# A change to a kernel

A Trainium2 kernel in raw Bass. Each change is traced through the code before it is run; then its result is given, and at the end why.

## The inputs

The reference program's inputs, by name, type and shape:

~~~text
x: float32 [32, 112, 256]
ctx_1024: float32 [32, 375, 256]
L0_attn_norm_w: float32 [256]
L0_attn_norm_b: float32 [256]
L0_attn_qkv_w: float32 [768, 256]
L0_attn_qkv_b: float32 [768]
L0_attn_proj_w: float32 [256, 256]
L0_attn_proj_b: float32 [256]
L0_xattn_w_cq: float32 [256]
L0_xattn_b_cq: float32 []
L0_xattn_w_c: float32 [256]
L0_xattn_b_c: float32 []
L0_xattn_w_q: float32 [256]
L0_xattn_b_q: float32 []
L0_xattn_W_l: float32 [256, 1024]
L0_xattn_b_l: float32 [256]
L0_ffn_gate_w: float32 [8, 256]
L0_ffn_correction_bias: float32 [8]
L0_ffn_Wg: float32 [8, 256, 128]
L0_ffn_Wu: float32 [8, 256, 128]
L0_ffn_Wd: float32 [8, 128, 256]
L0_ffn_Wg_s: float32 [256, 128]
L0_ffn_Wu_s: float32 [256, 128]
L0_ffn_Wd_s: float32 [128, 256]
~~~

## The kernel

This version passes the check below. Parts that the changes do not touch are left out, as marked.

~~~python
from contextlib import ExitStack
import numpy as np
import concourse.bass as bass
from concourse import mybir
F32 = mybir.dt.float32
F32R = mybir.dt.float32r
ALU = mybir.AluOpType
ACT = mybir.ActivationFunctionType
AX = mybir.AxisListType.X
P = 128
STREAMS = 4
LN_EPS = 1e-5
NEXP = 8
# ... lines 14 to 17 left out
def is_first(g):
    return isinstance(g, int) and g == 0
def f32(ap):
    return ap.bitcast(F32)
def decoder_layer(nc, x, ctx, ctx_t, norm_w, norm_b, qkv_wt, qk_b, v_b, proj_wt, proj_b, w_cq, b_cq, w_c, b_c,
                  w_q, b_q, wl_t, b_l, gate_t, corr, wg, wu, wd, wg_s, wu_s, wd_s, ident_in, tri8_in,
                  tri4_in, diag_in, out):
    B, L, D = x.shape
    S = ctx.shape[1]
    KB = D // P
    I = wg.shape[2]
# ... lines 29 to 46 left out
    with outer:
        bank = [outer.enter_context(nc.psum_tensor(f"bank{n}", [P, 512], F32)) for n in range(8)]
        ident = outer.enter_context(nc.sbuf_tensor("ident", [P, P], F32))
        held = outer.enter_context(nc.sbuf_tensor("held", [P, 1], F32))
        x2_st = outer.enter_context(nc.semaphore("x2_stored"))
        def osb(name, shape, dt=F32):
            return outer.enter_context(nc.sbuf_tensor(name, shape, dt))
        def osem(name):
            return outer.enter_context(nc.semaphore(name))
# ... lines 56 to 64 left out
        gate_f = osb("gate_f", [P, KB, NEXP])
        gate = osb("gate", [P, KB, 2 * NEXP], F32R)
# ... lines 67 to 74 left out
        gate_in, gate_hi_ok, gate_ok = osem("gate_in"), osem("gate_hi"), osem("gate_ready")
# ... lines 76 to 82 left out
        wqkv_hi, wqkv_lo = osb("wqkv_hi", [P, KB, 3 * D], F32R), osb("wqkv_lo", [P, KB, 3 * D], F32R)
# ... lines 84 to 132 left out
        def moments3(dve, g):
            dve.wait_ge(x2n_in, 16 * (g + 1))
            if not is_first(g):
                dve.wait_ge(r3_ok, g)
            for t in range(T):
                dve.bn_stats(st3[:, t, :], x2n[:, t, :]).then_inc(st3_ok, 1)
            dve.wait_ge(st3_ok, T * (g + 1))
            dve.tensor_copy(held[:, 0:1], mhalf2[:, 0:1])
            for t in range(T):
                dve.bn_aggr(mv3[:, t, :], st3[:, t, :]).then_inc(mv3_ok, 1)
# ... lines 143 to 160 left out
        def copy_logits(act, g, b):
            act.wait_ge(lg_mm, g + 1)
            act.activation(lgt[:, :], b[0:2 * NEXP, :], ACT.Copy).then_inc(lgt_ok, 1)
# ... lines 164 to 173 left out
        def exp_logits(act, g):
            act.wait_ge(lg_ok, g + 1)
            act.activation(den[:, :, :], lg[:, :, :], ACT.Exp, scale=-1.0).then_inc(eneg_ok, 1)
        def copy_cw(act, g, b):
# ... lines 178 to 180 left out
            act.activation(cwt[:, :], b[0:NEXP, :], ACT.Copy).then_inc(cwt_ok, 1)
        def sum_logits(dve, g):
            dve.wait_ge(t_lg, g + 1)
            dve.tensor_copy(lg2[:, :, :], h_bank[1][:, 0:T * 2 * NEXP].rearrange("p (t n) -> p t n", t=T)).then_inc(lg2_ok, 1)
            dve.wait_ge(lg2_ok, g + 1)
            dve.tensor_tensor(lg[:, :, :], lg2[:, :, 0:NEXP], lg2[:, :, NEXP:2 * NEXP], ALU.add).then_inc(lg_ok, 1)
# ... lines 187 to 229 left out
        with ExitStack() as c1:
            def sb(name, shape, dt=F32):
                return c1.enter_context(nc.sbuf_tensor(name, shape, dt))
            def sem(name):
                return c1.enter_context(nc.semaphore(name))
            v_bank = bank[6:8]
            z_bank = bank[4:6]
            m_bank = bank[6]
# ... lines 238 to 240 left out
            wqkv_f = ctxf[:, 2:4, :, :].rearrange("p g b d -> p (g b d)").rearrange("p (k n) -> p k n", k=KB)
            wl_f = sb("wl_f", [P, 4 * KB, D])
            wp_hi, wp_lo = (w[:, 0:KB * D].rearrange("p (k n) -> p k n", k=KB) for w in (w2_hi, w2_lo))
# ... lines 244 to 246 left out
            nw, nb, nwq = sb("nw", [P, KB]), sb("nb", [P, KB]), sb("nwq", [P, KB])
            qk_bias = sb("qk_bias", [L, 2 * D])
            v_bias, v_bias0 = sb("v_bias", [P, KB]), sb("v_bias0", [P, KB])
# ... lines 250 to 265 left out
            qk_bias0 = x1[:, 2:4, :].rearrange("p g d -> p (g d)")
# ... lines 267 to 269 left out
            wp_f = ct[:, :, :, :].rearrange("p g k t -> p (g k t)")[:, 0:KB * D].rearrange("p (k n) -> p k n", k=KB)
            c_hi, c_lo = sb("c_hi", [P, G, KB, L], F32R), sb("c_lo", [P, G, KB, L], F32R)
            ctw = sb("ctw", [P, G, KB, L])
            nb_wide = ctw[:, 0, :, :]
# ... lines 274 to 280 left out
            mneg, msum, minv = sb("mneg", [G, 1]), sb("msum", [G, 1]), sb("minv", [G, 1])
            mexp, mrow = sb("mexp", [G, L]), sb("mrow", [G, L])
            shared_f = wl_f[:, KB:2 * KB + 1, :].rearrange("p b d -> p (b d)")
# ... lines 284 to 295 stand in the diff
            st1_ok, mv1_ok, ln1_step = sem("ln1_stats"), sem("ln1_moments"), sem("ln1_scalars")
            hh_ok, res0_ok, res_ok = sem("hh_ready"), sem("residual_scaled"), sem("residual_ready")
            t_h, h_hi_ok, h_lo_ok = sem("h_transposed"), sem("h_hi_ready"), sem("h_lo_ready")
            qk_mm, qk_ok = sem("qk_product"), sem("qk_copied")
            v_mm, v_ok = sem("v_product"), sem("v_ready")
            sc_mm, smx_ok, exp_ok, sinv_ok = sem("scores_product"), sem("scores_max"), sem("scores_exp"), sem("scores_inv_sum")
            w_hi_ok, w_lo_ok = sem("probs_hi_ready"), sem("probs_lo_ready")
            g_mm, g_ok = sem("probs_proj_product"), sem("probs_proj_copied")
            ao_mm, x1_ok, st2_ok, mv2_ok = sem("attention_out"), sem("x1_ready"), sem("ln2_stats"), sem("ln2_moments")
            r2a_ok, r2_ok, c_ok, x1b_ok = sem("ln2_var_eps"), sem("ln2_rstd"), sem("c_ready"), sem("x1_biased")
            rdot_ok = sem("row_term_ready")
            t_c, ct_ok, c_hi_ok, c_lo_ok = sem("c_transposed"), sem("ct_ready"), sem("c_hi_ready"), sem("c_lo_ready")
            ctw01_ok, ctw23_ok = sem("c_weighted_by_act"), sem("c_weighted_by_dve")
            s_mm, smx2_ok, exp2_ok, sinv2_ok = sem("similarity"), sem("sim_max"), sem("sim_exp"), sem("sim_inv_sum")
            m4_ok = sem("row_max_ready")
            t_a, at_ok = sem("a_transposed"), sem("a_columns_ready")
            c2q_mm, c2q_ok = sem("c2q_product"), sem("c2q_copied")
            t_x, x_hi_ok, x_lo_ok = sem("c2q_transposed"), sem("c2q_hi_ready"), sem("c2q_lo_ready")
            x3_ok, x3_hi_ok, x3_lo_ok = sem("c_c2q_ready"), sem("c_c2q_hi_ready"), sem("c_c2q_lo_ready")
            t_m, mneg_ok, mexp_ok, minv_ok, mrow_ok = sem("m_transposed"), sem("m_max"), sem("m_exp"), sem("m_inv_sum"), sem("b_att_rows")
            b_mm, cb_ok = sem("b_att_widened"), sem("c_times_b_att")
# ... lines 317 to 338 stand in the diff
                load_context(0, 0)
                sp.dma_start(wp_f[:, :, :], proj_wt.rearrange("(k p) n -> p k n", p=P)).then_inc(wp_in, 16)
                load_context(0, 1)
                sp.dma_start(wl_f[:, :, :], wl_t.rearrange("(k p) n -> p k n", p=P)).then_inc(wl_in, 16)
                sp.dma_start(pb_wide[:, :], proj_b.partition_broadcast(L)).then_inc(early_in, 16)
                sp.dma_start(wcq[:, :], w_cq).then_inc(early_in, 16)
                sp.dma_start(wq[:, :], w_q).then_inc(early_in, 16)
                def load_shared():
                    sp.wait_ge(wl_lo_ok, 2)
                    for half, w in enumerate((wg_s, wu_s)):
                        sp.dma_start(gate_up_weights(shared_f)[:, half, :, :], w.rearrange("(k p) n -> p k n", p=P)).then_inc(shared_in, 16)
                    sp.dma_start(shared_f[:, GU:GU + D], wd_s).then_inc(shared_in, 16)
                def load_first_experts():
                    for e in range(2):
                        for half, w in enumerate((wg, wu)):
                            sp.dma_start(gate_up_weights(w_f01[:, e, :])[:, half, :, :], w[e].rearrange("(k p) n -> p k n", p=P)).then_inc(w01_in, 16)
                        sp.dma_start(w_f01[:, e, GU:GU + D], wd[e]).then_inc(w01_in, 16)
                def group(i, last):
                    batch = sp.snap(G * i)
# ... lines 358 to 371 stand in the diff
                        sp.wait_ge(h3_ok, T)
                        sp.wait_ge(x2_st, 16 * 4)
# ... lines 374 to 385 stand in the diff
                            sp.wait_ge(c2q_mm, G * i + j + 1)
                            for half, w in enumerate((wg, wu)):
                                sp.dma_start(gate_up_weights(w_staged[j])[:, half, :, :],
# ... lines 389 to 403 stand in the diff
                sp.dma_start(bl_wide[:, :], b_l.partition_broadcast(L)).then_inc(late_in, 16)
                sp.dma_start(wc_wide[:, :], w_c.partition_broadcast(L)).then_inc(late_in, 16)
                for n, b in enumerate((b_cq, b_c, b_q)):
                    sp.dma_start(b3[:, n:n + 1], b.partition_broadcast(L)).then_inc(late_in, 16)
                sp.dma_start(gate_f[:, :, :], gate_t.rearrange("(k p) n -> p k n", p=P)).then_inc(gate_in, 16)
                sp.dma_start(corr_w[:, :], corr.partition_broadcast(P)).then_inc(wk_in, 16)
                sp.dma_start(tri8[:, :, :], tri8_in.partition_broadcast(P)).then_inc(wk_in, 16)
                sp.dma_start(tri4[:, :, :], tri4_in.partition_broadcast(P)).then_inc(wk_in, 16)
# ... lines 412 to 418 left out
            def _(pe):
                def turn_h(j):
                    pe.wait_ge(hh_ok, j + 1)
                    for k in range(KB):
                        t = pe.transpose(bank[j][:, k * L:(k + 1) * L], hh[:, j, k * P:(k + 1) * P], ident[0:L, 0:L])
                    t.then_inc(t_h, 1)
                def turn_h_pair(g, q):
                    pe.wait_ge(hh_ok, G * g + 2 * q + 2)
                    for j in (2 * q, 2 * q + 1):
                        for k in range(KB):
# ... lines 429 to 440 stand in the diff
                                         nb[:, k:k + 1], start=(k == 0), stop=(k == KB - 1))
                last.then_inc(vbias_mm, 1)
                def z_of(j):
# ... lines 444 to 456 left out
                def group(i, last_group):
                    ev = [G * i + j + 1 for j in range(G)]
                    def qk_product(j):
                        pe.wait_ge(h_lo_ok, ev[j])
                        for k in range(KB):
                            t = slice(j * L, (j + 1) * L)
                            last = mm3(pe, bank[j][0:L, :], h_hi[:, k, t], h_lo[:, k, t], wqkv_hi[:, k, 0:2 * D],
                                       wqkv_lo[:, k, 0:2 * D], k == 0, k == KB - 1)
                        last.then_inc(qk_mm, 1)
                    def gate_up_early(n, w_hi, w_lo):
                        for half, dst in enumerate((bank[n], bank[2 + n])):
# ... lines 468 to 488 left out
                    def probs_proj(j):
                        if j == 0 and is_first(i):
                            pe.wait_ge(wp_lo_ok, 1)
# ... lines 492 to 578 left out
                    if last_group:
                        pe.wait_ge(gate_ok, 1)
# ... lines 581 to 609 left out
                    pe.transpose(m_bank[0:G, 0:L], m4[:, :], ident[0:L, 0:L]).then_inc(t_m, 1)
# ... lines 611 to 621 left out
                    for j in range(G):
                        last = pe.matmul(m_bank[:, j * L:(j + 1) * L], ident[0:G, j:j + 1].to_broadcast([G, P]), mrow[:, :],
# ... lines 624 to 634 left out
                    if last_group:
# ... lines 636 to 640 left out
                        gate_up_early(1, wqkv_hi[:, 0, :], wqkv_lo[:, 0, :])
                        pe.wait_ge(af_ok, 1)
                        pe.wait_ge(w01_lo_ok, 2)
                        gate_up_early(0, wqkv_hi[:, 1, :], wqkv_lo[:, 1, :])
                        pe.wait_ge(cwt_ok, 1)
                        pe.wait_ge(cb_ok, i + 1)
# ... lines 647 to 653 stand in the diff
                group(NGRP - 1, True)
            @block.scalar
            def _(act):
                def residual(g):
                    act.wait_ge(x_in, 16 * (g + 1))
                    act.wait_ge(ln1_step, LN1_STEPS * (g + 1))
                    if not is_first(g):
                        act.wait_ge(x1_ok, G * g)
                    for j in range(G):
                        act.activation(res[:, j, :], xt[:, j, :], ACT.Identity, bias=ln1[:, 9, j:j + 1],
                                       scale=ln1[:, 7, j:j + 1]).then_inc(res0_ok, 1)
                def wz_high(g, j):
                    act.wait_ge(wz_ok, G * g + j + 1)
                    act.activation(wz_hi[:, j, :, :], wz[:, j, :, :], ACT.Copy).then_inc(wz_hi_ok, 1)
                def h_high(j):
                    act.wait_ge(t_h, j + 1)
                    act.activation(h_hi[:, :, j * L:(j + 1) * L], bank[j][:, 0:KB * L].rearrange("p (k t) -> p k t", k=KB),
                                   ACT.Copy).then_inc(h_hi_ok, 1)
                def h_high_pair(g, q):
                    act.wait_ge(t_h, G * g + 2 * q + 2)
                    act.activation(h_hi[:, :, 2 * q * L:(2 * q + 2) * L], t_bank[:, 0:2 * KB * L].rearrange("p (k t) -> p k t", k=KB),
                                   ACT.Copy).then_inc(h_hi_ok, 2)
                def group(i, last):
# ... lines 677 to 684 left out
                    def probs_high(j):
                        act.wait_ge(sinv_ok, ev[j])
                        for half in range(KB):
                            n = slice(half * D, (half + 1) * D)
                            w = act.activation(op_hi[j][:, n], bank[j][:, n], ACT.Copy, scale=sinv[:, j, half:half + 1])
# ... lines 690 to 696 left out
                    def probs_proj_copy(j):
                        act.wait_ge(g_mm, ev[j])
                        act.activation(qg[j][:, :], bank[j][:, :], ACT.Copy).then_inc(g_ok, 1)
                    def ct_copy(j):
                        act.wait_ge(t_c, ev[j])
                        act.activation(ct[:, j, :, :], bank[j][:, 0:KB * L].rearrange("p (k t) -> p k t", k=KB), ACT.Copy).then_inc(ct_ok, 1)
                    def c_weighted(j):
                        if j == 0 and is_first(i):
                            act.wait_ge(early_in, 16 * EARLY_LOADS)
                        act.wait_ge(ct_ok, ev[j])
                        for k in range(KB):
                            w = act.activation(ctw[:, j, k, :], ct[:, j, k, :], ACT.Identity, bias=wq[:, k:k + 1], scale=wcq[:, k:k + 1])
                        w.then_inc(ctw01_ok, 1)
                    def c_high():
                        act.wait_ge(ct_ok, ev[G - 1])
                        act.activation(c_hi[:, :, :, :], ct[:, :, :, :], ACT.Copy).then_inc(c_hi_ok, 1)
# ... lines 713 to 716 left out
                    def c2q_copy(j):
                        act.wait_ge(c2q_mm, ev[j])
                        act.wait_ge(sinv2_ok, ev[j])
                        act.activation(tmp[j][0:L, 0:D], bank[j][0:L, 0:D], ACT.Copy, scale=sinv2[:, j:j + 1]).then_inc(c2q_ok, 1)
                    def x_high(j):
                        act.wait_ge(t_x, ev[j])
                        act.activation(op_hi[j][:, 0:KB * L], bank[j][:, 0:KB * L], ACT.Copy).then_inc(x_hi_ok, 1)
                    def x3_high(j):
                        act.wait_ge(x3_ok, ev[j])
                        act.activation(op_hi[j][:, KB * L:2 * KB * L], tmp[j][:, D:D + KB * L], ACT.Copy).then_inc(x3_hi_ok, 1)
                    def a_columns(j):
                        act.wait_ge(t_a, ev[j])
                        act.activation(at[j], bank[j][0:SB, 0:NSB * L], ACT.Copy).then_inc(at_ok, 1)
                    def wl_high(part):
                        if part == 0:
                            act.wait_ge(wl_in, 16)
                        n = slice(part * KB, (part + 1) * KB)
                        act.activation(wl_hi[:, n, :], wl_f[:, KB + part * KB:KB + (part + 1) * KB, :], ACT.Copy).then_inc(wl_hi_ok, 1)
                    if not is_first(i):
                        wz_high(i - 1, 0)
                        wz_high(i - 1, 1)
# ... lines 738 to 746 stand in the diff
                    exps(0)
                    exps(1)
                    probs_high(0)
                    exps(2)
# ... lines 751 to 769 left out
                    if last:
                        act.wait_ge(w01_in, 96)
                        act.activation(wqkv_hi[:, 0, :], w_f01[:, 0, :], ACT.Copy).then_inc(w01_hi_ok, 1)
                    probs_proj_copy(3)
                    if last:
                        copy_logits(act, 0, h_bank[1])
                        act.activation(wqkv_hi[:, 1, :], w_f01[:, 1, :], ACT.Copy).then_inc(w01_hi_ok, 1)
# ... lines 777 to 798 left out
                    act.activation(mexp[:, :], m_bank[0:G, 0:L], ACT.Exp, bias=mneg[:, :], accum_out=msum[:, :]).then_inc(mexp_ok, 1)
# ... lines 800 to 809 left out
                    if last:
                        act.activation(silu_warm[:, :], mhalf2[:, 0:1], ACT.Silu)
                        act.wait_ge(wx_in[DONE], 48)
                        act.activation(w2_hi[:, :], w_staged[0][:, :], ACT.Copy).then_inc(e_hi_ok, 1)
# ... lines 814 to 816 left out
                        act.activation(op_hi0[:, :], af[0][:, :], ACT.Copy).then_inc(a_hi_ok, 1)
# ... lines 818 to 821 left out
                            wz_high(i, j)
                    else:
                        residual(i + 1)
# ... lines 825 to 835 stand in the diff
                group(NGRP - 1, True)
            @block.gpsimd
            def _(pool):
                def ln1_scalars(g):
# ... lines 840 to 846 left out
                    def step(ins):
                        done[0] += 1
                        ins.then_inc(ln1_step, 1)
                        if done[0] < LN1_STEPS:
                            pool.wait_ge(ln1_step, LN1_STEPS * g + done[0])
                    step(pool.tensor_tensor(row[0], var, eps[:, :], ALU.add))
                    step(pool.tensor_tensor(row[1], row[0], mhalf[:, :], ALU.pow))
                    step(pool.tensor_tensor(row[2], var, row[1], ALU.mult))
                    step(pool.tensor_tensor(row[3], row[2], row[1], ALU.mult))
                    step(pool.tensor_tensor(row[4], row[3], eps[:, :], ALU.add))
                    step(pool.tensor_tensor(row[5], row[4], mhalf[:, :], ALU.pow))
                    step(pool.tensor_tensor(row[6], row[5], row[1], ALU.mult))
                    step(pool.tensor_tensor(row[7], row[1], one[:, :], ALU.add))
                    step(pool.tensor_tensor(row[8], mean, row[1], ALU.mult))
                    step(pool.tensor_tensor(row[9], row[8], mone[:, :], ALU.mult))
# ... lines 862 to 865 left out
                def wz_low(g, j):
                    pool.wait_ge(wz_ok, G * (g + 1))
                    pool.wait_ge(wz_hi_ok, G * g + j + 1)
                    pool.tensor_tensor(wz_lo[:, j, :, :], wz[:, j, :, :], f32(wz_hi[:, j, :, :]), ALU.subtract).then_inc(wz_lo_ok, 1)
                def group(i, last):
                    ev = [G * i + j + 1 for j in range(G)]
                    if is_first(i):
                        pool.wait_ge(early_in, 16 * EARLY_LOADS)
# ... lines 874 to 879 left out
                    if last:
                        pool.wait_ge(shared_hi_ok, 1)
                        pool.tensor_tensor(shared_lo[:, 0:GU + D], shared_f[:, :], f32(shared_hi[:, 0:GU + D]), ALU.subtract).then_inc(shared_lo_ok, 1)
# ... lines 883 to 887 left out
                    def w01_low(e):
                        pool.wait_ge(w01_hi_ok, e + 1)
                        pool.tensor_tensor(wqkv_lo[:, e, :], w_f01[:, e, :], f32(wqkv_hi[:, e, :]), ALU.subtract).then_inc(w01_lo_ok, 1)
# ... lines 891 to 901 left out
                    pool.tensor_tensor(c_lo[:, :, :, :], ct[:, :, :, :], f32(c_hi[:, :, :, :]), ALU.subtract).then_inc(c_lo_ok, 1)
                    if is_first(i):
                        pool.wait_ge(late_in, 16 * LATE_LOADS)
# ... lines 905 to 909 left out
                    if last:
                        w01_low(1)
                        pool.wait_ge(e_hi_ok, 1)
                        pool.tensor_tensor(w2_lo[:, :], w_staged[0][:, :], f32(w2_hi[:, :]), ALU.subtract).then_inc(e_lo_ok, 1)
                        pool.wait_ge(sg_ok, 2)
                        pool.wait_ge(cw_in, 16)
                        pool.tensor_tensor(sg[1][:, :], sg[1][:, :], cw_wide0[:, 0, :], ALU.mult).then_inc(sgw_ok, 1)
# ... lines 917 to 923 left out
            def _(dve):
                def ln1_stats(g, j):
                    if j == 0:
                        dve.wait_ge(x_in, 16 * (g + 1))
                        if not is_first(g):
                            dve.wait_ge(ln1_step, LN1_STEPS * g)
                    dve.bn_stats(st1[:, j, :], xt[:, j, :]).then_inc(st1_ok, 1)
                def ln1_moments(g):
                    dve.wait_ge(st1_ok, G * (g + 1))
                    dve.tensor_copy(held[0:L, 0:1], mhalf[:, 0:1])
# ... lines 934 to 940 stand in the diff
                        dve.tensor_scalar(hh[:, j, :], xt[:, j, :], mv1[:, j, 0:1], ln1[:, 6, j:j + 1], ALU.subtract,
                                          ALU.mult).then_inc(hh_ok, 1)
                def x2_sum(g, q):
# ... lines 944 to 947 left out
                def h_low(j):
                    dve.wait_ge(h_hi_ok, j + 1)
                    t = slice(j * L, (j + 1) * L)
                    dve.tensor_tensor(h_lo[:, :, t], bank[j][:, 0:KB * L].rearrange("p (k t) -> p k t", k=KB),
                                      f32(h_hi[:, :, t]), ALU.subtract).then_inc(h_lo_ok, 1)
                def h_low_pair(g, q):
                    dve.wait_ge(h_hi_ok, G * g + 2 * q + 2)
                    t = slice(2 * q * L, (2 * q + 2) * L)
                    dve.tensor_tensor(h_lo[:, :, t], t_bank[:, 0:2 * KB * L].rearrange("p (k t) -> p k t", k=KB),
                                      f32(h_hi[:, :, t]), ALU.subtract).then_inc(h_lo_ok, 2)
                def group(i, last):
                    ev = [G * i + j + 1 for j in range(G)]
                    def qk_sum(j):
                        dve.wait_ge(qk_mm, ev[j])
                        if j == 0 and is_first(i):
                            dve.wait_ge(bias_ok, 1)
                        dve.tensor_tensor(qg[j][0:L, :], bank[j][0:L, :], qk_bias[:, :], ALU.add).then_inc(qk_ok, 1)
# ... lines 965 to 970 left out
                    def probs_low(j):
                        dve.wait_ge(w_hi_ok, ev[j])
                        for half in range(KB):
                            n = slice(half * D, (half + 1) * D)
                            w = dve.scalar_tensor_tensor(op_lo[j][:, n], bank[j][:, n], sinv[:, j, half:half + 1], f32(op_hi[j][:, n]),
                                                         ALU.mult, ALU.subtract)
# ... lines 977 to 985 left out
                    def c_rows(j):
                        dve.wait_ge(r2_ok, ev[j])
                        dve.wait_ge(mv2_ok, ev[j])
                        dve.tensor_scalar(c[:, j, :], x1[:, j, :], mv2[:, j, 0:1], r2[:, j:j + 1], ALU.subtract, ALU.mult).then_inc(c_ok, 1)
                    def x_low(j):
                        dve.wait_ge(x_hi_ok, ev[j])
                        dve.tensor_tensor(op_lo[j][:, 0:KB * L], bank[j][:, 0:KB * L], f32(op_hi[j][:, 0:KB * L]),
                                          ALU.subtract).then_inc(x_lo_ok, 1)
                    def x3_product(j):
                        dve.wait_ge(x_hi_ok, ev[j])
                        dve.tensor_tensor(tmp[j][:, D:D + KB * L].rearrange("p (k t) -> p k t", k=KB),
                                          bank[j][:, 0:KB * L].rearrange("p (k t) -> p k t", k=KB), ct[:, j, :, :], ALU.mult).then_inc(x3_ok, 1)
                    def x3_low(j):
                        dve.wait_ge(x3_hi_ok, ev[j])
                        dve.tensor_tensor(op_lo[j][:, KB * L:2 * KB * L], tmp[j][:, D:D + KB * L], f32(op_hi[j][:, KB * L:2 * KB * L]),
                                          ALU.subtract).then_inc(x3_lo_ok, 1)
                    def c_weighted(j):
                        dve.wait_ge(ct_ok, ev[j])
                        for k in range(KB):
                            w = dve.tensor_scalar(ctw[:, j, k, :], ct[:, j, k, :], wcq[:, k:k + 1], wq[:, k:k + 1], ALU.mult, ALU.add)
                        w.then_inc(ctw23_ok, 1)
                    def wz_sum(j):
                        for k in range(KB):
                            w = dve.scalar_tensor_tensor(wz[:, j, k, :], wl_f[:, 3 * KB + k, :], q2c[:, j, k:k + 1], wl_f[:, k, :], ALU.mult, ALU.add)
                        w.then_inc(wz_ok, 1)
                    def wz_low_last(j):
                        dve.wait_ge(wz_hi_ok, ev[j])
                        dve.tensor_tensor(wz_lo[:, j, :, :], wz[:, j, :, :], f32(wz_hi[:, j, :, :]), ALU.subtract).then_inc(wz_lo_ok, 1)
                    def wl_low(part):
                        dve.wait_ge(wl_hi_ok, part + 1)
                        n = slice(part * KB, (part + 1) * KB)
                        dve.tensor_tensor(wl_lo[:, n, :], wl_f[:, KB + part * KB:KB + (part + 1) * KB, :], f32(wl_hi[:, n, :]), ALU.subtract).then_inc(wl_lo_ok, 1)
                    def row_term(j):
                        dve.wait_ge(c_ok, ev[j])
                        if j:
                            dve.wait_ge(rdot_ok, ev[j - 1])
                        dve.scalar_tensor_tensor(cwc[:, :], c[:, j, :], 1.0, wc_wide[:, :], ALU.mult, ALU.mult,
                                                 accum_out=rdot[:, j:j + 1]).then_inc(rdot_ok, 1)
                    def sim_max(j):
                        dve.wait_ge(s_mm, ev[j])
                        dve.reduce_max(smx2[:, j:j + 1], bank[j][0:L, 0:S], AX, negate=True).then_inc(smx2_ok, 1)
                    qk_sum(0)
                    qk_sum(1)
# ... lines 1029 to 1069 stand in the diff
                    x1_sum(0)
                    x1_stats(0)
                    dve.wait_ge(st2_ok, ev[0])
                    dve.tensor_copy(held[0:L, 0:1], mhalf[:, 0:1])
                    x1_moments(0)
                    if is_first(i):
                        dve.wait_ge(early_in, 16 * EARLY_LOADS)
# ... lines 1077 to 1104 left out
                    if is_first(i):
                        dve.wait_ge(late_in, 16 * LATE_LOADS)
                        dve.reduce_sum(b_sum[:, :], b3[:, :], AX).then_inc(b_sum_ok, 1)
                        dve.wait_ge(b_sum_ok, 1)
                        for j in range(G):
                            ln1_stats(i + 1, j)
                    if last:
                        moments3(dve, 1)
# ... lines 1113 to 1121 left out
                    row_term(3)
                    dve.wait_ge(smx2_ok, ev[G - 1])
                    dve.wait_ge(rdot_ok, ev[G - 1])
                    dve.scalar_tensor_tensor(m4[:, :], rdot[:, :], b_sum[:, 0:1], smx2[:, :], ALU.add,
# ... lines 1126 to 1131 stand in the diff
                    dve.reduce_max(mneg[:, :], m_bank[0:G, 0:L], AX, negate=True).then_inc(mneg_ok, 1)
                    if last:
                        normalise3(dve, 1)
                    else:
# ... lines 1136 to 1142 left out
                    dve.tensor_scalar(mrow[:, :], mexp[:, :], minv[:, 0:1], None, ALU.mult).then_inc(mrow_ok, 1)
# ... lines 1144 to 1156 left out
                    if last:
# ... lines 1158 to 1160 left out
                        dve.tensor_tensor(af[0][:, :], bank[2][:, :], sg[0][:, :], ALU.mult).then_inc(af_ok, 1)
                    dve.wait_ge(b_mm, i + 1)
                    b_wide = m_bank[:, 0:TOK].rearrange("p (g t) -> p g t", g=G)
                    for k in range(KB):
                        w = dve.tensor_tensor(cb[:, :, k, :], ct[:, :, k, :], b_wide, ALU.mult)
# ... lines 1166 to 1172 left out
                    else:
# ... lines 1174 to 1183 left out
                        dve.tensor_tensor(op_lo0[:, :], af[0][:, :], f32(op_hi0[:, :]), ALU.subtract).then_inc(a_lo_ok, 1)
# ... lines 1185 to 1187 left out
                        dve.tensor_tensor(af[1][:, :], bank[3][:, :], sg[1][:, :], ALU.mult).then_inc(af_ok, 1)
# ... lines 1189 to 1195 left out
                dve.wait_ge(x2_st, 16)
                dve.memset(held[:, 0:1], 0.0).then_inc(x2_ok, PAIRS)
                dve.wait_ge(x2_ok, PAIRS)
                dve.wait_ge(consts, 4)
# ... lines 1200 to 1221 stand in the diff
                with dve.Fori(1, NGRP - 1) as i:
                    group(i, False)
                group(NGRP - 1, True)
        with ExitStack() as c2:
            def sb(name, shape, dt=F32):
                return c2.enter_context(nc.sbuf_tensor(name, shape, dt))
            def sem(name):
                return c2.enter_context(nc.semaphore(name))
            g_bank, u_bank, y_bank = bank[0:2], bank[2:4], bank[4:6]
            AHEAD = 2
            w_f = [None] * DONE + w_staged + [sb(f"w_f{e}", [P, GU + D]) for e in range(DONE + STAGED, NEXP)]
            w_hi = [wqkv_hi[:, e, :] for e in range(DONE)] + [w2_hi] + [sb(f"w_hi{e}", [P, GU + D], F32R) for e in range(DONE + 1, NEXP)] + [shared_hi]
            w_lo = [wqkv_lo[:, e, :] for e in range(DONE)] + [w2_lo] + [sb(f"w_lo{e}", [P, GU + D], F32R) for e in range(DONE + 1, NEXP)] + [shared_lo]
# ... lines 1235 to 1237 left out
            cw_wide = [cw_wide0, sb("cw_wide1", [P, NEXP, FFN_TOKENS])]
            a_hi = [op_hi0] + [sb(f"a_hi{b}", [P, FFN_TOKENS], F32R) for b in range(1, AHEAD + 1)]
            a_lo = [op_lo0] + [sb(f"a_lo{b}", [P, FFN_TOKENS], F32R) for b in range(1, AHEAD + 1)]
            x2_in = [sem(f"x2_{p}_in") for p in range(2)]
            out_st = sem("out_stored")
            y_mm, out_ok = sem("down_product"), sem("out_ready")
# ... lines 1244 to 1246 left out
            def _(sp):
                def load_x2(g, p):
                    sp.dma_start(x2t[p][:, :, :], x2_g[:, bass.ds(T * g, T), :]).then_inc(x2_in[p], 16)
                def spread_early(p):
                    sp.dma_start(cw_wide[p][:, 0:EARLY, :], cw_dram[p][0:EARLY, :].partition_broadcast(P)).then_inc(cw_in, 16)
                def spread_rest(p):
                    sp.dma_start(cw_wide[p][:, EARLY:NEXP, :], cw_dram[p][EARLY:NEXP, :].partition_broadcast(P)).then_inc(cw_rest_in, 16)
# ... lines 1254 to 1459 left out
    D = a["x"].shape[2]
# ... lines 1461 to 1482 left out
~~~

## The check

Each version is built for the chip and then run in the instruction-level simulator with its race detector on. The run must end, and the outputs must be finite and agree with the reference within bounds. A version can fail by a data race, a semaphore race, a deadlock, NaN or inf, wrong values, a read of memory that it has not written, or a refusal by the build. The simulator fills memory that was never written with NaN and refuses most reads of bytes that still belong to an earlier tile.

## Change 1, to the kernel above

~~~diff
--- before.py
+++ after.py
@@ -284,12 +284,14 @@
             assert GU + D == (KB + 1) * D
             q2c = sb("q2c", [P, G, KB])
             cb = ctw
-            w_in, wp_in, wl_in, x_in = sem("qkv_weights_in"), sem("proj_weights_in"), sem("l_weights_in"), sem("x_in")
+            w_in = [sem(f"qkv_weights{k}_in") for k in range(KB)]
+            wp_in, wl_in, x_in = sem("proj_weights_in"), sem("l_weights_in"), sem("x_in")
+            norm_in, ident_ok, bias_in = sem("norm_weights_in"), sem("identity_in"), sem("biases_in")
             early_in, late_in = sem("early_constants_in"), sem("late_constants_in")
             cx_in = [sem(f"context{j}_in") for j in range(G)]
             wide = sem("nb_widened")
             nwq_ok, qk_bias_ok = sem("q_norm_scale"), sem("qk_bias_sum")
-            w_split, wp_hi_ok, wp_lo_ok = sem("qkv_weights_split"), sem("proj_weights_hi"), sem("proj_weights_lo")
+            w_high, w_low, wp_hi_ok, wp_lo_ok = sem("qkv_weights_hi"), sem("qkv_weights_lo"), sem("proj_weights_hi"), sem("proj_weights_lo")
             wl_hi_ok, wl_lo_ok = sem("l_weights_hi"), sem("l_weights_lo")
             bias_mm, vbias_mm, bias_ok = sem("bias_product"), sem("v_bias_product"), sem("bias_ready")
             consts = sem("constants_set")
@@ -317,22 +319,23 @@
             q2c_ok, wz_ok, wz_hi_ok, wz_lo_ok = sem("q2c_ready"), sem("c_weights_ready"), sem("c_weights_hi"), sem("c_weights_lo")
             z_mm, x2_ok = sem("z_product"), sem("x2_ready")
             b_sum_ok = sem("b_sum_ready")
-            QKV_LOADS, EARLY_LOADS, LATE_LOADS = 6, 3, 5
-            QKV_SPLITS = 2 * 2 * KB
+            EARLY_LOADS, LATE_LOADS = 3, 5
+            QKV_SPLITS = 2 * KB
             qkv_parts = [(slice(0, D), nwq), (slice(D, 3 * D), nw)]
             x_tiles = x.rearrange("b t d -> t b d")
             x2_tiles = x2_dram.rearrange("(b t) d -> t b d", t=L)
-            LN1_STEPS = 10
+            LN1_STEPS, LN1_HH = 10, 7
             block = c1.enter_context(nc.Block())
             @block.sync
             def _(sp):
                 sp.dma_start(xt[:, :, :], x_tiles[:, 0:G, :]).then_inc(x_in, 16)
-                sp.dma_start(ident[:, :], ident_in).then_inc(w_in, 16)
-                sp.dma_start(nw[:, :], norm_w).then_inc(w_in, 16)
-                sp.dma_start(nb[:, :], norm_b).then_inc(w_in, 16)
-                sp.dma_start(wqkv_f[:, :, :], qkv_wt.rearrange("(k p) n -> p k n", p=P)).then_inc(w_in, 16)
-                sp.dma_start(qk_bias0[:, :], qk_b.partition_broadcast(L)).then_inc(w_in, 16)
-                sp.dma_start(v_bias0[:, :], v_b).then_inc(w_in, 16)
+                sp.dma_start(nw[:, :], norm_w).then_inc(norm_in, 16)
+                sp.dma_start(nb[:, :], norm_b).then_inc(norm_in, 16)
+                for k in range(KB):
+                    sp.dma_start(wqkv_f[:, k, :], qkv_wt[k * P:(k + 1) * P, :]).then_inc(w_in[k], 16)
+                sp.dma_start(ident[:, :], ident_in).then_inc(ident_ok, 16)
+                sp.dma_start(qk_bias0[:, :], qk_b.partition_broadcast(L)).then_inc(bias_in, 16)
+                sp.dma_start(v_bias0[:, :], v_b).then_inc(bias_in, 16)
                 def load_context(batch, j):
                     sp.dma_start(ctxtf[:, j, :, :], ctx_t[bass.ds(batch + j, 1)].rearrange("o (k p) s -> p (o k) s", p=P)).then_inc(cx_in[j], 16)
                     sp.dma_start(ctxf[0:SB, j, :, :], ctx[bass.ds(batch + j, 1)].rearrange("o (k p) d -> p (o k) d", p=SB)).then_inc(cx_in[j], 16)
@@ -358,14 +361,14 @@
                     if not last:
                         sp.wait_ge(hh_ok, G * (i + 1))
                         sp.wait_ge(res0_ok, G * (i + 1))
-                        sp.wait_ge(w_in, 16)
+                        sp.wait_ge(ident_ok, 16)
                         sp.dma_start(xt[:, :, :], x_tiles[:, bass.ds(batch + G, G), :]).then_inc(x_in, 16)
                     if last:
                         load_shared()
                     if not is_first(i):
                         for j in range(2, G):
                             sp.wait_ge(c2q_mm, G * (i - 1) + j + 1)
-                            sp.wait_ge(w_in, 16)
+                            sp.wait_ge(ident_ok, 16)
                             load_context(batch, j)
                     if last:
                         load_first_experts()
@@ -374,12 +377,12 @@
                         load_norm(sp, 1)
                     if not is_first(i):
                         sp.wait_ge(x2_ok, PAIRS * (i + 1))
-                        sp.wait_ge(w_in, 16)
+                        sp.wait_ge(ident_ok, 16)
                         sp.dma_start(x2_tiles[:, bass.ds(batch - G, G), :], x2b[:, :, :]).then_inc(x2_st, 16)
                     if not last:
                         for j in range(2):
                             sp.wait_ge(c2q_mm, G * i + j + 1)
-                            sp.wait_ge(w_in, 16)
+                            sp.wait_ge(ident_ok, 16)
                             load_context(batch + G, j)
                     if last:
                         for j in range(STAGED):
@@ -389,15 +392,15 @@
                                              w[DONE + j].rearrange("(k p) n -> p k n", p=P)).then_inc(wx_in[DONE + j], 16)
                             sp.dma_start(w_staged[j][:, GU:GU + D], wd[DONE + j]).then_inc(wx_in[DONE + j], 16)
                         sp.wait_ge(cwt_ok, 1)
-                        sp.wait_ge(w_in, 16)
+                        sp.wait_ge(ident_ok, 16)
                         sp.dma_start(cw_dram[0], cwt[:, :]).then_inc(cw_st, 16)
                         sp.wait_ge(cw_st, 16)
                         sp.dma_start(cw_wide0[:, 0:EARLY, :], cw_dram[0][0:EARLY, :].partition_broadcast(P)).then_inc(cw_in, 16)
                         sp.dma_start(cw_wide0[:, EARLY:NEXP, :], cw_dram[0][EARLY:NEXP, :].partition_broadcast(P)).then_inc(cw_rest_in, 16)
                         sp.wait_ge(x2_ok, PAIRS * (i + 2))
-                        sp.wait_ge(w_in, 16)
+                        sp.wait_ge(ident_ok, 16)
                         sp.dma_start(x2_tiles[:, bass.ds(batch, G), :], x2b[:, :, :]).then_inc(x2_st, 16)
-                sp.wait_ge(w_split, QKV_SPLITS)
+                sp.wait_ge(w_low, QKV_SPLITS)
                 sp.wait_ge(vbias_mm, 1)
                 for j in range(2, G):
                     load_context(0, j)
@@ -429,12 +432,14 @@
                             n = (2 * k + j - 2 * q) * L
                             t = pe.transpose(t_bank[:, n:n + L], hh[:, j, k * P:(k + 1) * P], ident[0:L, 0:L])
                     t.then_inc(t_h, 2)
+                pe.wait_ge(wide, 1)
+                for k in range(KB):
+                    pe.wait_ge(w_in[k], 16)
+                    last = pe.matmul(m_bank[0:L, :], nb_wide[:, k, :], wqkv_f[:, k, 0:2 * D], start=(k == 0), stop=(k == KB - 1))
+                last.then_inc(bias_mm, 1)
+                pe.wait_ge(ident_ok, 16)
                 for j in range(G):
                     turn_h(j)
-                pe.wait_ge(wide, 1)
-                for k in range(KB):
-                    last = pe.matmul(m_bank[0:L, :], nb_wide[:, k, :], wqkv_f[:, k, 0:2 * D], start=(k == 0), stop=(k == KB - 1))
-                last.then_inc(bias_mm, 1)
                 for half in range(KB):
                     for k in range(KB):
                         last = pe.matmul(v_bank[1][:, half:half + 1], wqkv_f[:, k, 2 * D + half * P:2 * D + (half + 1) * P],
@@ -647,7 +652,7 @@
                         turn_h3(pe, 1)
                         for j in range(G):
                             z_c(i, j)
-                pe.wait_ge(w_split, QKV_SPLITS)
+                pe.wait_ge(w_low, QKV_SPLITS)
                 group(0, False)
                 with pe.Fori(1, NGRP - 1) as i:
                     group(i, False)
@@ -738,9 +743,6 @@
                         v_copy(0)
                         wz_high(i - 1, 2)
                         wz_high(i - 1, 3)
-                    if is_first(i):
-                        act.wait_ge(wp_in, 16)
-                        act.activation(wp_hi[:, :, :], wp_f[:, :, :], ACT.Copy).then_inc(wp_hi_ok, 1)
                     if last:
                         act.wait_ge(shared_in, 48)
                         act.activation(shared_hi[:, 0:GU + D], shared_f[:, :], ACT.Copy).then_inc(shared_hi_ok, 1)
@@ -825,11 +827,14 @@
                         h_high_pair(i + 1, 1)
                 act.wait_ge(nwq_ok, 1)
                 for k in range(KB):
+                    act.wait_ge(w_in[k], 16)
                     for n, scale in qkv_parts:
-                        act.activation(wqkv_hi[:, k, n], wqkv_f[:, k, n], ACT.Copy, scale=scale[:, k:k + 1]).then_inc(w_split, 1)
+                        act.activation(wqkv_hi[:, k, n], wqkv_f[:, k, n], ACT.Copy, scale=scale[:, k:k + 1]).then_inc(w_high, 1)
                 for j in range(G):
                     h_high(j)
                 residual(0)
+                act.wait_ge(wp_in, 16)
+                act.activation(wp_hi[:, :, :], wp_f[:, :, :], ACT.Copy).then_inc(wp_hi_ok, 1)
                 group(0, False)
                 with act.Fori(1, NGRP - 1) as i:
                     group(i, False)
@@ -934,7 +939,7 @@
                     for j in range(G):
                         dve.bn_aggr(mv1[:, j, :], st1[:, j, :]).then_inc(mv1_ok, 1)
                 def normalise_h(g):
-                    dve.wait_ge(ln1_step, LN1_STEPS * (g + 1))
+                    dve.wait_ge(ln1_step, LN1_STEPS * g + LN1_HH)
                     if not is_first(g):
                         dve.wait_ge(t_h, G * g)
                     for j in range(G):
@@ -1029,41 +1034,37 @@
                     if last:
                         moments3(dve, 0)
                     qk_sum(2)
-                    if not last and not is_first(i):
-                        ln1_stats(i + 1, 0)
-                    if not last and not is_first(i):
-                        ln1_stats(i + 1, 1)
+                    def next_stats(j):
+                        if not last and not is_first(i):
+                            ln1_stats(i + 1, j)
+                    qk_sum(0)
+                    qk_sum(1)
+                    if last:
+                        moments3(dve, 0)
+                    qk_sum(2)
                     qk_sum(3)
-                    if not last and not is_first(i):
-                        ln1_stats(i + 1, 2)
                     score_max(0)
-                    if not last and not is_first(i):
-                        ln1_stats(i + 1, 3)
                     score_max(1)
                     inv_sum(0)
                     score_max(2)
                     inv_sum(1)
+                    next_stats(0)
                     probs_low(0)
                     score_max(3)
-                    if is_first(i):
-                        dve.wait_ge(wp_hi_ok, 1)
-                        dve.tensor_tensor(wp_lo[:, :, :], wp_f[:, :, :], f32(wp_hi[:, :, :]), ALU.subtract).then_inc(wp_lo_ok, 1)
                     inv_sum(2)
                     probs_low(1)
                     if last:
                         normalise3(dve, 0)
                     inv_sum(3)
+                    next_stats(1)
                     probs_low(2)
+                    next_stats(2)
                     if is_first(i):
                         wl_low(0)
                     probs_low(3)
+                    next_stats(3)
                     if is_first(i):
                         wl_low(1)
-                    if is_first(i):
-                        dve.wait_ge(gate_in, 16)
-                        dve.tensor_copy(gate[:, :, 0:NEXP], gate_f[:, :, :]).then_inc(gate_hi_ok, 1)
-                        dve.wait_ge(gate_hi_ok, 1)
-                        dve.tensor_tensor(gate[:, :, NEXP:2 * NEXP], gate_f[:, :, :], f32(gate[:, :, 0:NEXP]), ALU.subtract).then_inc(gate_ok, 1)
                     if last:
                         h3_low(dve, 0, h3_hi0, h3_lo0)
                     dve.wait_ge(res_ok, G * (i + 1))
@@ -1126,6 +1127,11 @@
                                              ALU.subtract).then_inc(m4_ok, G)
                     dve.wait_ge(exp2_ok, ev[G - 1])
                     dve.reciprocal(sinv2[:, :], ssum2[:, :]).then_inc(sinv2_ok, G)
+                    if is_first(i):
+                        dve.wait_ge(gate_in, 16)
+                        dve.tensor_copy(gate[:, :, 0:NEXP], gate_f[:, :, :]).then_inc(gate_hi_ok, 1)
+                        dve.wait_ge(gate_hi_ok, 1)
+                        dve.tensor_tensor(gate[:, :, NEXP:2 * NEXP], gate_f[:, :, :], f32(gate[:, :, 0:NEXP]), ALU.subtract).then_inc(gate_ok, 1)
                     if last:
                         route_groups(dve, 0)
                     dve.wait_ge(t_m, i + 1)
@@ -1200,22 +1206,25 @@
                 for j in range(G):
                     ln1_stats(0, j)
                 ln1_moments(0)
-                dve.wait_ge(w_in, 16 * QKV_LOADS)
+                dve.wait_ge(norm_in, 32)
                 dve.tensor_copy(nb_wide[:, :, :], nb[:, :].unsqueeze(2).to_broadcast([P, KB, L])).then_inc(wide, 1)
                 dve.tensor_scalar(nwq[:, :], nw[:, :], ATT_SCALE, None, ALU.mult).then_inc(nwq_ok, 1)
                 dve.wait_ge(nwq_ok, 1)
+                for k in range(KB):
+                    for part, (n, scale) in enumerate(qkv_parts):
+                        dve.wait_ge(w_high, 2 * k + part + 1)
+                        dve.scalar_tensor_tensor(wqkv_lo[:, k, n], wqkv_f[:, k, n], scale[:, k:k + 1], f32(wqkv_hi[:, k, n]),
+                                                 ALU.mult, ALU.subtract).then_inc(w_low, 1)
                 normalise_h(0)
-                dve.wait_ge(w_split, QKV_SPLITS // 2)
-                for k in range(KB):
-                    for n, scale in qkv_parts:
-                        dve.scalar_tensor_tensor(wqkv_lo[:, k, n], wqkv_f[:, k, n], scale[:, k:k + 1], f32(wqkv_hi[:, k, n]),
-                                                 ALU.mult, ALU.subtract).then_inc(w_split, 1)
                 for j in range(G):
                     h_low(j)
                 dve.wait_ge(bias_mm, 1)
+                dve.wait_ge(bias_in, 32)
                 dve.tensor_tensor(qk_bias[:, :], m_bank[0:L, :], qk_bias0[:, :], ALU.add).then_inc(qk_bias_ok, 1)
                 dve.wait_ge(qk_bias_ok, 1)
                 dve.tensor_scalar(qk_bias[:, 0:D], qk_bias[:, 0:D], ATT_SCALE, None, ALU.mult).then_inc(bias_ok, 1)
+                dve.wait_ge(wp_hi_ok, 1)
+                dve.tensor_tensor(wp_lo[:, :, :], wp_f[:, :, :], f32(wp_hi[:, :, :]), ALU.subtract).then_inc(wp_lo_ok, 1)
                 dve.wait_ge(vbias_mm, 1)
                 dve.tensor_tensor(v_bias[:, :], v_bank[1][:, 0:KB], v_bias0[:, :], ALU.add).then_inc(bias_ok, 1)
                 group(0, False)
~~~

### Trace

1. Hunks in order.
 - 284: `w_in` becomes KB semaphores; new `norm_in`, `ident_ok`, `bias_in`; `w_split` becomes `w_high` and `w_low`.
 - 317: `QKV_LOADS` goes; `QKV_SPLITS` becomes 2·KB; `LN1_HH = 7`; the SP loads of `nw`, `nb`, `wqkv_f`, `ident`, `qk_bias0`, `v_bias0` are reordered and retargeted.
 - 358, 374, 389: SP waits on `w_in` become `ident_ok`; the final wait is on `w_low`.
 - 429: the PE bias matmul into bank 6 goes ahead of `turn_h` (banks 0 to 3).
 - 647: PE waits `w_low`.
 - 738, 825: `wp_hi` moves to the ACT prologue; weight highs wait per k.
 - 934: `normalise_h` waits for 7 steps.
 - 1029: DVE group: `next_stats`, a run of `qk_sum` calls, `wp_lo` and gate blocks removed.
 - 1126: the gate split is put after `sinv2`.
 - 1200: DVE prologue: weight lows before `normalise_h`, `bias_in` wait, `wp_lo`.

2. Load semaphores. D = 256 follows from `wqkv_f[:, k, 0:2 * D]` feeding a 512-column bank and D = KB·P, so KB = 2. `norm_in` gets two increments of 16 and DVE waits 32, the full count, before reading `nb` and `nw`. `bias_in` likewise gets 2·16 and is waited at 32 before `qk_bias0` is added. Each `w_in[k]` gets one DMA and is waited at 16. The Trainium skill's DMA page says only the full count shows that the data landed; every wait here is on the full count. `ident_ok` gets 16, and PE waits 16 before the first transpose. These close.

3. Can the prologue form a cycle? DVE: `norm_in`, `wide`, `nwq_ok`, then `w_high` 1 to 4. ACT: `nwq_ok`, then `w_in[0]`, two highs, `w_in[1]`, two highs; it waits on `t_h` only afterwards. PE: `wide`, `w_in[0]`, `w_in[1]`, bias matmul, `ident_ok`, then `hh_ok`. DVE reaches `normalise_h(0)` after `w_high` 4, which needs no `hh_ok`. No cycle.

4. Weight lows. For k = 0 the part-0 wait is `w_high >= 1`, part 1 is 2; for k = 1 they are 3 and 4. ACT issues in the same order with one increment each, and each low reads only the slice its own high wrote. `w_low` ends at 4 = `QKV_SPLITS`, which SP and PE wait for. ACT reads `nw` directly as `scale`; it is behind `nwq_ok`, which DVE raises only after `norm_in` 32. Closed.

5. Does SP's wait on `w_low` still protect `wqkv_f`, which lies in `ctxf[:, 2:4]`? `load_context(0, 2)` and `(0, 3)` come after `w_low` 4 and `vbias_mm` 1. `w_low` 4 covers ACT and DVE reads (each low is after its high); `vbias_mm` is on PE's later matmul, and the skill states that matmuls complete in program order, so it covers the bias matmul too. Closed.

6. `LN1_HH = 7`. Pool's `step` increments after each op and waits for its own count; step 7 writes `row[6]`. `normalise_h` reads `ln1[:, 6]` and `mv1` mean, so 10g + 7 is enough. Step 9 still reads `mean`: can DVE overwrite `mv1` for g+1 first? `ln1_stats(g+1, 0)` waits `ln1_step >= 10(g+1)`, ahead of `ln1_moments`. Closed.

7. `wp_hi` and `wp_lo`. ACT waits `wp_in` 16 after `residual(0)`; SP issues that load before its `w_low` wait, so it is not held. DVE waits `wp_hi_ok` 1, then writes `wp_lo`. `wp_f` lies in `ct`; `ct_copy` is later on ACT and needs `t_c` from a chain through DVE's group, which is behind `wp_lo` in DVE order. Closed.

8. The gate move: `gate_in` then the same two operations, still only when `is_first(i)`. PE waits `gate_ok` only in the last group. Closed.

9. Hunk 1029 read as the resulting text. Unchanged lines just above it are `qk_sum(0)` and `qk_sum(1)`. The hunk's context opens with `if last: moments3(dve, 0)` and `qk_sum(2)`; these are kept. Then come the added `def next_stats`, then added `qk_sum(0)`, `qk_sum(1)`, `if last: moments3(dve, 0)`, `qk_sum(2)`, and the kept `qk_sum(3)`. Is an earlier copy removed? The minus lines are only `ln1_stats` guards and later blocks. So DVE issues sums 0, 1, 2, 0, 1, 2, 3: seven increments of `qk_ok` per group.

10. Values for group 0: the first pass takes `qk_ok` to 1, 2, 3. The repeated `qk_sum(0)` makes it 4, `(1)` 5, `(2)` 6, `(3)` 7. PE's `qk_product` raises `qk_mm` four times, and the repeated sums wait for 1, 2, 3, already met. The repeated `qk_sum(0)` therefore reads bank 0 and writes `qg[0][0:L, :]` with no wait on whatever uses `qg[0]`.

11. Who uses it? PE's lines 468 to 488 are left out, so the exact wait is not visible; `qk_ok` is the signal each sum raises, and per-item waits elsewhere use `ev[j] = G * i + j + 1`. A reader released at 1 for j = 0 reads `qg[0]` while the repeated sum rewrites it, and nothing in `qk_sum` holds DVE back. A reader for j = 3 released at 4 is released by the repeated `qk_sum(0)`, before `qk_sum(3)` has written `qg[3]`. Bank 0 is also reused as the scores and probabilities (`probs_low` reads `bank[j]`), so the DVE re-read is unordered against PE's next write there.

12. Middle group i = 1: `ev` is 5 to 8 while `qk_ok` is already 7 on entry. Waits for 5, 6 and 7 are met by the previous group's surplus, before any sum of this group. The lead grows by 3 per group. No wait becomes unreachable, since counts only run high, so this does not deadlock. All increments come from the strict-FIFO DVE queue, so which one meets a wait is fixed.

13. The last group also runs `moments3(dve, 0)` twice, taking `st3_ok` to 2T and `mv3_ok` to 2T early. The later `moments3(dve, 1)` then waits `st3_ok >= 2T`, which the repeat already met, so its `bn_aggr` no longer waits for its own `bn_stats`. This is a second fault, met much later.

14. Weighing: the prologue changes close. The duplicated `qk_sum` calls break order in group 0 on every schedule, since no edge runs from PE's consumers back to the repeats. The first forecast failure is unordered access to `qg[j]` or `bank[j]`, a data race reported ahead of any comparison of outputs.

Verdict before the run: it fails with a data race (chance of passing: 3 in 100).

### Result

The version failed with a data race.

~~~text
PsumBankConflict: PSUM bank conflict (core 0): DVE READ(bank0) and the earlier PE WRITE(bank0) both use PSUM bank 0, partitions 0-31, and nothing orders them: the earlier instruction is PE instruction #40 and engine DVE is only synchronized with PE instructions through #32.
Prior Instruction I-284 :  PE Matmult out=[dt.float32@bank0_set+256:[[512, 128], [1, 256]]] in=[dt.float32@qg0_set+256:[[512, 112], [1, 256]], dt.float32@qg0_set+128:[[512, 112], [1, 128]]] start_tensor_calc=True stop_tensor_calc=True tile_size=(128, 128) tile_position=(0, 0)  update:S[scores_product]++1
Current Instruction I-2052 : DVE TensorTensor wait:S[bias_ready]>=1 out=[dt.float32@qg0_set:[[512, 112], [1, 512]]] in=[dt.float32@bank0_set:[[512, 112], [1, 512]], dt.float32@qk_bias_set:[[512, 112], [1, 512]]] op=AluOpType.add  update:S[qk_copied]++1
~~~

## Trying a fix

Steps 9 to 11 found it: I-2052 is the repeated `qk_sum(0)` reading bank 0 and writing `qg0`, while I-284, PE #40, writes its scores there; DVE is synchronized only through #32. Each sum, and `moments3(dve, 0)`, must be issued once, so the second copy goes.

~~~diff
--- before.py
+++ after.py
@@ -1038,9 +1038,4 @@
                         if not last and not is_first(i):
                             ln1_stats(i + 1, j)
-                    qk_sum(0)
-                    qk_sum(1)
-                    if last:
-                        moments3(dve, 0)
-                    qk_sum(2)
                     qk_sum(3)
                     score_max(0)
~~~

The kept copy issues sums 0, 1, 2 and then 3, so `qk_ok` rises by four per group and meets `ev` again. `moments3(dve, 0)` runs once, so `st3_ok` is T before `moments3(dve, 1)`. `next_stats` stays where the change put it. The remaining risk is a fault the race hid, in the moved `wp_lo` or gate split or the earlier `normalise_h`, where left-out Pool and PE lines matter; the printed waits close, so a pass is likely. Chance of passing: 90 in 100.

The patched version passed the check.

The run confirms that the patched version passes; it was not run on a chip. The patch cures the fault: it removes only the repeated calls and adds no wait, and `next_stats` and the moved prologue, `wp_lo` and gate lines stay. Dropping the earlier copies instead would leave the same order of calls. No run tested the moved hunks one by one, so the pass proves none of them alone.

## Why change 1 failed

The rule is the message's: a DVE read and a PE write of one PSUM bank on the same partition quadrant need an order between them. Before the change each sum ran once per group, before its own `qk_ok` increment; that the scores matmul waits on that count is likely, but the wait stands in left-out lines.

A chip would be exposed too: the Trainium skill's PSUM page says that such an overlap in one bank and quadrant raises a collision error and spoils the read. Without overlap in time, a scores matmul for j = 3 released at 4 by the repeated `qk_sum(0)` could still read `qg[3]` before `qk_sum(3)` has written it.

The trace in hindsight. The forecast was right. Step 9 decided it by counting the sums, and steps 10 and 11 reached the pair. Step 11 leaned on left-out PE lines for the consumer's wait; the message supplies the consumer, the scores matmul. Step 7's chain to `ct_copy` and step 8's "only in the last group" also rest partly on left-out lines. The patched version keeps the prologue and gate lines, so the check met no fault in them. Step 13's second fault, the doubled `moments3(dve, 0)`, went with the same patch; no run reached it.

To carry over. When a diff regroups calls that bump a semaphore, write out the resulting call list from context plus added lines and count the increments per group: when a repeated call's wait is already met, that wait does not order it after the bank's next write or the buffer's readers, so look for another edge that does.
